# A change to a kernel

A Trainium2 kernel in raw Bass. Each change is traced through the code before it is run; then its result is given, and at the end why.

## The inputs

The reference program's inputs, by name, type and shape:

~~~text
x: float32 [64, 64, 1024]
itok_B_8_3872: int32 [64]
itok_B_0_7: int32 [64]
itok_B_0_2: int32 [64]
condB_codebook: float32 [64]
L0_cond_log_dt: float32 [64]
L0_cond_C: float32 [64, 64, 2]
L0_cond_log_A_real: float32 [64, 64]
L0_cond_A_imag: float32 [64, 64]
L0_cond_D: float32 [64]
L1_cond_W: float32 [1024, 1024]
L1_cond_Wr: float32 [8, 1024]
L1_cond_A: float32 [8, 16, 1024]
L1_cond_B: float32 [8, 1024, 16]
L2_cond_W: float32 [1024, 1024]
L2_cond_lora_A: float32 [5, 1024, 32]
L2_cond_lora_B_w: float32 [1024, 32]
L3_cond_weight: float32 [1024, 1024]
L3_cond_scale_log: float32 [1024, 8, 1]
L3_cond_lora_A: float32 [64, 1024]
L3_cond_lora_B: float32 [1024, 64]
~~~

## The kernel

This version passes the check below. Parts that the changes do not touch are left out, as marked.

~~~python
from contextlib import ExitStack
import math
import concourse.bass as bass
from concourse import mybir
F32 = mybir.dt.float32
F32R = mybir.dt.float32r
I32 = mybir.dt.int32
U32 = mybir.dt.uint32
ALU = mybir.AluOpType
ACT = mybir.ActivationFunctionType
AX_X = mybir.AxisListType.X
P = 128
BANK = 512
# ... lines 14 to 17 left out
def resid_stack_kernel(nc, x, lengths, languages, labels, codebook, log_dt, C_ri, log_A_real, A_imag, D_skip,
                       W1, Wr, A_lang, B_lang, W2, A_lab, B_lab, W3, scale_log, A3_lora, B3_lora, out):
    B, H, L = x.shape
    N = A_imag.shape[1]
    NC = L // P
    E, R, _ = A_lang.shape
    ER = E * R
    NL, _, RL = A_lab.shape
    LR = NL * RL
    R3 = A3_lora.shape[0]
    K_CODES = codebook.shape[0]
    HB = 2
    TILES = H // HB
    SPAN = 32
    LOWC = ER + E + LR
    C_H, C_LOG, C_LOW = L, L + ER, L + ER + E
    MW = L + LOWC
    EW = L + ER
    KP = 2 * P
    PARTS = P // SPAN
    MULT = SPAN + 2 * PARTS + 2
    assert (B, N, ER, LR, HB * B, L // SPAN) == (64, 64, 128, 160, P, SPAN)
    MT = EW // P
    kpad = nc.dram_tensor("kpad", [H, 2, KP], F32, kind="Internal").ap()
    cursor = [(nc.sbuf_base + 31) // 32 * 32]
    def place(name, shape, dt, at=None):
        off = cursor[0] if at is None else at
        size = 4 * math.prod(shape[1:])
        t = nc.alloc_sbuf_tensor_at(name, shape, dt, offset=off)
        cursor[0] = off + (size + 31) // 32 * 32
        return t
    QUARTERS = 4
    QO = L // QUARTERS
    QT_TILES = QO // P
    QCOLS = QT_TILES * L
    ident = place("ident", [P, P], F32)
    iota = place("iota", [P, K_CODES], F32)
# ... lines 55 to 65 left out
    region_carry = cursor[0]
    QT = place("QT", [P, NC, EW], F32)
# ... lines 68 to 73 left out
    cursor[0] = after_lowrank
    Bw3 = place("Bw3", [P, NC, 3 * RL], F32)
    A3 = [place("A3a", [P, NC, QO], F32)]
    region_q = cursor[0]
# ... lines 78 to 92 left out
    E1 = place("E1", [P, NC, EW], F32, at=region_m)
    A2 = place("A2", [P, NC, L], F32)
    LA = place("LA", [P, NC, NL, RL], F32)
    W2s = place("W2s", [P, 2, L], F32)
    B3s = place("B3s", [2 * R3, L], F32R)
    A3hh = place("A3hh", [2 * R3, L], F32R)
    A3lo = place("A3lo", [2 * R3, L], F32R)
    assert cursor[0] <= region_carry, (cursor[0], region_carry)
    A3.append(place("A3b", [P, NC, QO], F32, at=region_lowrank))
    m32 = place("m32", [P, 2, QO], F32)
# ... lines 103 to 110 stand in the diff
    turns = place("turns", [P, H, MULT], F32)
    rem = place("rem", [P, H, MULT], F32)
# ... lines 113 to 119 left out
    Kl = place("Kl", [H, P], F32R)
    assert cursor[0] <= region_q + 4 * (5 * QCOLS + 2 * 1024)
# ... lines 122 to 137 stand in the diff
    len_f = place("len_f", [P, B], F32)
    ids_i = place("ids_i", [P, 2], I32)
    ids_f = place("ids_f", [P, 2], F32)
    lidx = place("lidx", [P, NC, B], F32)
    zpad = place("zpad", [H, 2, P], F32)
    cbw = place("cbw", [P, 4, K_CODES], F32)
# ... lines 144 to 149 stand in the diff
    at_quant2, at_quant3 = (region_q + 4 * (n * QCOLS + 2 * 1024) for n in (5, 6))
    X = place("X", [P, HB, HB * NC, SPAN], F32, at=at_quant2)
    XT = place("XT", [P, HB, HB * NC, SPAN], F32)
    assert cursor[0] <= at_quant3
    QB = place("QB", [P, HB, PARTS, SPAN], F32, at=at_quant3)
# ... lines 155 to 170 left out
    SL_ROWS = NC // HB
# ... lines 172 to 182 left out
    with ExitStack() as ctx:
        bank = [ctx.enter_context(nc.psum_tensor(f"bank{n}", [P, BANK], F32)) for n in range(8)]
        def sem(name):
            return ctx.enter_context(nc.semaphore(name))
        ld_kgen, ld_codes, ld_ids, ld_d = sem("ld_kgen"), sem("ld_codes"), sem("ld_ids"), sem("ld_d")
        ld_b3, ld_a3, ld_rank, ld_blang, ld_la = sem("ld_b3"), sem("ld_a3"), sem("ld_rank"), sem("ld_blang"), sem("ld_la")
        ld_w1, ld_scale = [sem(f"ld_w1_block{it}") for it in range(NC)], sem("ld_scale")
# ... lines 190 to 197 stand in the diff
        tab_rem, tab_sin, tab_pow, tab_out = sem("tab_rem"), sem("tab_sin"), sem("tab_pow"), sem("tab_out")
# ... lines 199 to 205 stand in the diff
        passed = {e: sem(f"waits_passed_{e}") for e in ("dve", "pool")}
        def hold(eng, name):
# ... lines 208 to 227 stand in the diff
        M_LAST = mno["m", LAST_Q, 0]
        KERN_IN = 6
# ... lines 230 to 233 left out
        def stage(j):
            return bank[jobno[j] % 2]
        def m_parts(q, mt):
            cols = slice(q * QO, (q + 1) * QO)
# ... lines 238 to 272 left out
        with nc.Block() as block:
            @block.sync
            def _(sp):
# ... lines 276 to 285 left out
                def load_within(i):
                    sp.wait_ge(t0_done, HB * i)
                    load_toep(i)
                def load_w2(ot):
                    sp.dma_start(W2s[:, ot % 2, :], W2[ot * P:(ot + 1) * P, :]).then_inc(ld_w2[ot % 2], 16)
# ... lines 291 to 319 stand in the diff
                for it in range(NC):
                    sp.dma_start(LA[:, it, :, :], A_lab[:, it * P:(it + 1) * P, :].rearrange("l i r -> i l r")).then_inc(ld_la, 16)
                def next_w3(q):
# ... lines 323 to 331 stand in the diff
                    next_w3(q)
                sp.wait_ge(stage_full, jobno["a3", 2, 3] + 1)
# ... lines 334 to 359 left out
            def _(pool):
# ... lines 361 to 386 left out
                def c_lo(i):
                    pool.wait_ge(ch_done, i + 1)
                    pool.tensor_tensor(Cl[:, :, :].rearrange("p h (k m) -> p h k m", k=PARTS), QC[:, :, :, :],
                                       Ch[:, :, :].bitcast(F32).rearrange("p h (k m) -> p h k m", k=PARTS), ALU.subtract).then_inc(cl_done, 1)
                n_step = [0]
                def step(ins):
                    n_step[0] += 1
# ... lines 394 to 399 stand in the diff
                pool.wait_ge(a3_pad, 1)
# ... lines 401 to 411 stand in the diff
                    step(pool.tensor_tensor(out, nx[:, 6, 0:w], b, ALU.add))
                def e1_diagonal(it):
                    pool.wait_ge(ld_w1[it], 16)
                    d = E1[:, it, it * P:(it + 1) * P]
                    pool.tensor_tensor(d, d, ident[:, :], ALU.add).then_inc(e1_ready, 1)
                def a2_diagonal(it):
                    pool.wait_ge(stage_free, jobno[("w2t", it, it // 4)] + 1)
                    d = A2[:, it, it * P:(it + 1) * P]
                    pool.tensor_tensor(d, d, ident[:, :], ALU.add).then_inc(a2_ready, 1)
                t = [nx[:, n, :] for n in range(6)]
# ... lines 422 to 456 stand in the diff
                madd(rem_n, turn_n, -TWO_PI[1], rem_n)
# ... lines 458 to 472 stand in the diff
                    if j == ("lap", MT - 1):
                        pool.wait_ge(lowrank_hi, 3)
                        pool.tensor_tensor(Ml[:, :, C_H:C_LOW], AT[:, :, :], Mh[:, :, C_H:C_LOW].bitcast(F32), ALU.subtract).then_inc(lowrank_lo, 1)
                        pool.tensor_tensor(Ml[:, :, C_LOW:MW], LAp[:, 0:NC, :], Mh[:, :, C_LOW:MW].bitcast(F32), ALU.subtract).then_inc(lowrank_lo, 1)
# ... lines 477 to 483 left out
                    elif name == "m":
# ... lines 485 to 487 left out
                        rows, hi, lo = m_parts(q, mt)
                        if mt == MT:
                            rows = slice(2 * RL, 3 * RL)
# ... lines 491 to 521 left out
            def _(pe):
# ... lines 523 to 592 left out
                def tile(i, next1, next2, next3, first=False):
# ... lines 594 to 611 left out
                        state_transpose(i + 3)
# ... lines 613 to 619 stand in the diff
                    for n in range(count):
                        last = one(stage(j), n)
                    last.then_inc(stage_full, 1)
                def scale_t():
                    pe.wait_ge(ld_scale, 16)
                    several(("scale",), NC, lambda ps, g: pe.transpose(ps[:, g * NC:(g + 1) * NC], scale8[:, g::NC], ident[0:NC, 0:NC]))
# ... lines 626 to 637 stand in the diff
                    factors = ((B3s[:, o:o + P], A3hh[:, cols]), (B3s[:, o:o + P], A3lo[:, cols]))
                    several(("delta", q, n), 2, lambda ps, m: pe.matmul(ps[:, :], *factors[m], start=(m == 0), stop=(m == 1)))
                def w2t(ot, half):
# ... lines 641 to 648 left out
                def codes():
# ... lines 650 to 655 left out
                def at(g):
# ... lines 657 to 660 left out
                def wrt():
                    several(("wrt",), NC, lambda ps, c: pe.transpose(ps[:, c * E:(c + 1) * E], Wr_nat[:, c * P:(c + 1) * P], ident[0:E, 0:E]))
                def qt0(part):
                    if part == 0:
                        pe.wait_ge(a2_ready, 1)
                        pe.wait_ge(stage_free, jobno[("w2t", 0, 1)] + 1)
# ... lines 667 to 688 stand in the diff
                    several(("lap", mt), NC, lambda ps, it: pe.matmul(
# ... lines 690 to 696 left out
                def kern(part):
# ... lines 698 to 701 left out
                    for h in range(part * H // 4, (part + 1) * H // 4):
                        last = pe.matmul(bank[2][0:SPAN, PARTS * h:PARTS * (h + 1)], Vt[:, h, :], X1T[:, h, 0:PARTS], start=True, stop=True)
# ... lines 704 to 757 left out
            def _(act):
# ... lines 759 to 839 left out
                def step(ins):
                    n_step[0] += 1
                    ins.then_inc(act_step, 1)
                    act.wait_ge(act_step, n_step[0])
# ... lines 844 to 846 left out
                def sines(k):
                    act.wait_ge(tab_rem, k + 1)
                    rows = slice(k * HH, (k + 1) * HH)
# ... lines 850 to 856 left out
                def state_columns():
# ... lines 858 to 862 left out
                    for hh, rows in enumerate((lo_n, hi_n)):
                        for n, (t, scale) in enumerate(((pow_r, 1.0), (pow_i, 1.0), (pow_i, -1.0))):
                            last = act.activation(coef[rows, :, :, n], t[rows, hh:H:HB, C_CHUNK:MULT], ACT.Copy, scale=scale)
                    last.then_inc(cols_ready, 1)
                def kernel_rows():
# ... lines 868 to 875 stand in the diff
                    step(act.activation(nat[:, 4, :], nat[:, 3, :], ACT.Sin, scale=0.5))
                    step(act.activation(nat[:, 5, :], nat[:, 3, :], ACT.Abs))
                    act.activation(nat[:, 6, :], nat[:, 5, :], ACT.Sin, bias=half_pi[0:H, 0:1], scale=-0.5).then_inc(nat_sin, 1)
                def init_quarter(q):
                    act.activation(qq[q][:, :, :].rearrange("p t k -> p (t k)"), cb[:, 0:1].to_broadcast([P, QCOLS]), ACT.Copy).then_inc(quant_init, 1)
                for j in order:
                    name, *which = j
# ... lines 883 to 897 stand in the diff
                        q, n = which
# ... lines 899 to 912 stand in the diff
                        take(j, tabs[:, :, :], stage(j)[:, 0:4 * H].rearrange("p (q h) -> p q h", q=4))
                    elif name == "at":
                        g = which[0]
# ... lines 916 to 936 stand in the diff
                        if mt == MT - 1:
                            act.wait_ge(stage_free, jobno[j] + 1)
                            act.activation(Mh[:, :, C_H:C_LOW], AT[:, :, :], ACT.Copy).then_inc(lowrank_hi, 1)
                            act.activation(Mh[:, :, C_LOW:MW], LAp[:, 0:NC, :], ACT.Copy).then_inc(lowrank_hi, 1)
# ... lines 941 to 946 left out
                    else:
                        q, mt = which
                        n = mno[j]
                        rows, hi, _ = m_parts(q, mt)
# ... lines 951 to 997 left out
            def _(dve):
# ... lines 999 to 1057 left out
                    def step(ins):
                        done[0] += 1
                        ins.then_inc(gate_step, 1)
                        dve.wait_ge(gate_step, GATE_STEPS * i + done[0])
# ... lines 1062 to 1139 left out
                def step(ins):
                    n_step[0] += 1
                    ins.then_inc(dve_step, 1)
                    dve.wait_ge(dve_step, n_step[0])
                def exp_to(dst, src, rows, w):
                    t = [ex[0:rows, n, 0:w] for n in range(6)]
                    bits = ex_bits[0:rows, 0:w]
                    step(dve.tensor_scalar(t[0], src, -87.0, 88.0, ALU.max, ALU.min))
                    step(dve.tensor_scalar(t[1], t[0], 1.0 / math.log(2.0), MAGIC, ALU.mult, ALU.add))
                    step(dve.tensor_scalar(t[2], t[1], MAGIC, None, ALU.subtract))
                    step(dve.scalar_tensor_tensor(t[3], t[2], -LN2_HI, t[0], ALU.mult, ALU.add))
                    step(dve.scalar_tensor_tensor(t[4], t[2], -LN2_LO, t[3], ALU.mult, ALU.add))
                    step(dve.tensor_scalar(t[5], t[4], 1.0 / math.factorial(7), None, ALU.mult))
                    for n in range(6, 0, -1):
                        step(dve.scalar_tensor_tensor(t[5], t[5], 1.0 / math.factorial(n), t[4], ALU.add, ALU.mult))
                    step(dve.tensor_scalar(t[5], t[5], 1.0, None, ALU.add))
                    step(dve.tensor_scalar(bits, t[2], 127.0, float(1 << 23), ALU.add, ALU.mult))
                    step(dve.tensor_tensor(dst, t[5], bits.bitcast(F32), ALU.mult))
# ... lines 1158 to 1175 left out
                while s >= 1:
                    mid, below, above = (tau[:, a:a + K_CODES - 2 * s + 1:2 * s] for a in (s, 0, 2 * s))
# ... lines 1178 to 1183 stand in the diff
                s = 1
                while s < K_CODES:
                    step(dve.tensor_copy(b[:, 0:s], a[:, 0:s]))
                    step(dve.tensor_tensor(b[:, s:], a[:, s:], a[:, 0:K_CODES - s], ALU.add))
                    a, b = b, (w2 if b is w1 else w1)
                    s *= 2
# ... lines 1190 to 1199 stand in the diff
                step(dve.reciprocal(inv_scale3[:, :, :], scale3[:, :, :]))
                dve.wait_ge(ld_ids, 80)
                step(dve.tensor_copy(len_f[:, :], len_i[:, :]))
                step(dve.tensor_tensor(mask[:, :, :], lidx[:, :, :], len_f[:, :].unsqueeze(1).broadcast_to([P, NC, B]), ALU.is_lt))
                step(dve.tensor_copy(ids_f[:, :], ids_i[:, :]))
                step(dve.tensor_scalar(langbias[:, :], iota[:, 0:E], ids_f[:, 0:1], 5.0, ALU.is_equal, ALU.mult))
                dve.tensor_scalar(labsel[:, :], iota[:, 0:NL], ids_f[:, 1:2], None, ALU.is_equal).then_inc(early_done, 1)
# ... lines 1207 to 1254 stand in the diff
                step(dve.tensor_copy(held[:, 0:1], cb[:, 0:1]))
                step(dve.tensor_copy(held[:, 1:K_CODES], kept_code[:, 0:K_CODES - 1]))
# ... lines 1257 to 1263 left out
                def rise_from(k, at, vf, qf):
                    k = nc.s_assert_within(k, 0, K_CODES - 1, skip_runtime_bounds_check_because="k is below n_kept")
                    assert n_ch == 2
                    for c in range(n_ch):
                        dve.wait_ge(dve_step, at - 1 + c)
                        dve.tensor_scalar(step_t[:, c, :], vf[:, c * CH:(c + 1) * CH], kept_tau[:, bass.ds(k, 1)], rise[:, bass.ds(k, 1)],
                                          ALU.is_gt, ALU.mult).then_inc(dve_step, 1)
                    for c in range(n_ch):
# ... lines 1272 to 1277 stand in the diff
                    tiles = slice(q * QT_TILES, (q + 1) * QT_TILES)
                    vf, df, qf = (t[:, :, :].rearrange("p t k -> p (t k)") for t in (vq, dq[q % 2], qq[q]))
# ... lines 1280 to 1288 left out
                    base = n_step[0]
# ... lines 1290 to 1308 left out
                        dve.tensor_tensor(qq[q][:, t, :], qq[q][:, t, :], vq[:, t, :], ALU.add).then_inc(v_used, 1)
# ... lines 1310 to 1315 stand in the diff
                    rows = slice(half * HH, (half + 1) * HH)
# ... lines 1317 to 1325 left out
                for half in range(2):
                    rows = slice(half * HH, (half + 1) * HH)
                    sine, cosine, mag = theta[:, rows, :], turns[:, rows, :], expo[:, rows, :]
# ... lines 1329 to 1407 left out
~~~

## The check

Each version is built for the chip and then run in the instruction-level simulator with its race detector on. The run must end, and the outputs must be finite and agree with the reference within bounds. A version can fail by a data race, a semaphore race, a deadlock, NaN or inf, wrong values, a read of memory that it has not written, or a refusal by the build. The simulator fills memory that was never written with NaN and refuses most reads of bytes that still belong to an earlier tile.

## Change 1, to the kernel above

~~~diff
--- before.py
+++ after.py
@@ -103,8 +103,7 @@
     assert cursor[0] <= after_lowrank
     scale8 = place("scale8", [NC, P * NC], F32, at=region_q + 4 * (4 * QCOLS + 2 * 1024))
     B3n = place("B3n", [P, NC, R3], F32, at=region_q + 4 * (5 * QCOLS + 2 * 1024))
-    B3raw = place("B3raw", [2 * R3, L], F32, at=region_q + 4 * (6 * QCOLS + 2 * 1024))
-    A3raw = place("A3raw", [2 * R3, L], F32)
+    A3raw = place("A3raw", [2 * R3, L], F32, at=region_q + 4 * (6 * QCOLS + 2 * 1024))
     HH = H // 2
     C_U, C_W, C_CHUNK = slice(SPAN, SPAN + PARTS), slice(SPAN + PARTS, SPAN + 2 * PARTS), SPAN + 2 * PARTS
     theta = place("theta", [P, H, MULT], F32, at=region_q)
@@ -122,16 +121,7 @@
     at_turns, at_expo = region_q + 4 * H * MULT, region_q + 12 * H * MULT
     toep = place("toep", [P, HB, 2, P], F32R, at=at_turns)
     Vt = place("Vt", [P, H, SPAN], F32, at=region_q - 4 * NC * QO)
-    nat = place("nat", [H, 16, N], F32, at=region_carry + 4 * 2 * EW)
-    logs = place("logs", [H, 1 + N], F32)
-    exps = place("exps", [H, 1 + N], F32)
-    c_in = place("c_in", [H, N, 2], F32)
-    nat4 = place("nat4", [H, 4, 2 * N], F32)
-    ex = place("ex", [P, 6, H], F32)
-    ex_bits = place("ex_bits", [P, H], I32)
-    nx = place("nx", [H, 7, 1 + N], F32)
-    nx_bits = place("nx_bits", [H, 1 + N], I32)
-    A_nat = place("A_nat", [P, L], F32)
+    A_nat = place("A_nat", [P, L], F32, at=region_carry + 4 * 2 * EW)
     Wr_nat = place("Wr_nat", [E, L], F32)
     BwIn = place("BwIn", [P, NC, RL], F32)
     len_i = place("len_i", [P, B], I32)
@@ -144,6 +134,16 @@
     cbs = place("cbs", [P, 4], F32)
     codesT = place("codesT", [K_CODES, 3, P], F32)
     sel = place("sel", [K_CODES, K_CODES], F32)
+    cursor[0] = max(cursor[0], region_carry + 4 * 5 * EW)
+    nat = place("nat", [H, 16, N], F32)
+    logs = place("logs", [H, 1 + N], F32)
+    exps = place("exps", [H, 1 + N], F32)
+    c_in = place("c_in", [H, N, 2], F32)
+    nat4 = place("nat4", [H, 4, 2 * N], F32)
+    ex = place("ex", [P, 6, H], F32)
+    ex_bits = place("ex_bits", [P, H], I32)
+    nx = place("nx", [H, 7, 1 + N], F32)
+    nx_bits = place("nx_bits", [H, 1 + N], I32)
     assert cursor[0] <= region_carry + 4 * NC * EW
     CB = NC * B
     SB = CB - B
@@ -190,8 +190,8 @@
         ld_c = sem("ld_c")
         ld_w2, ld_w3 = [sem("ld_w2a"), sem("ld_w2b")], [sem(f"ld_w3_tile{t}") for t in range(QT_TILES)]
         kpad_stored = sem("kpad_stored")
-        consts_ready, pool_step, bw_ready, e1_ready, a2_ready = (
-            sem("consts_ready"), sem("pool_step"), sem("bw_ready"), sem("e1_ready"), sem("a2_ready"))
+        ident_ready, consts_ready, pool_step, bw_ready, e1_ready, a2_ready = (
+            sem("ident_ready"), sem("consts_ready"), sem("pool_step"), sem("bw_ready"), sem("e1_ready"), sem("a2_ready"))
         dve_step, act_step, stage_full, stage_free = sem("dve_step"), sem("act_step"), sem("stage_full"), sem("stage_free")
         places_ready, sel_ready, early_done = sem("places_ready"), sem("sel_ready"), sem("early_done")
         nat_rem, nat_sin, nat4_ready = sem("nat_rem"), sem("nat_sin"), sem("nat4_ready")
@@ -199,7 +199,7 @@
         exp_ready, exp_done, cols_ready, a3_pad = sem("exp_ready"), sem("exp_done"), sem("cols_ready"), sem("a3_pad")
         kern_full, kern_taken, kernT_full = sem("kern_full"), sem("kern_taken"), sem("kernT_full")
         kf_ready, kh_ready, kl_ready = sem("kf_ready"), sem("kh_ready"), sem("kl_ready")
-        b3_hi, b3_lo = sem("b3_hi"), sem("b3_lo")
+        b3t_full, b3_hi, b3_lo, qt0_full = sem("b3t_full"), sem("b3_hi"), sem("b3_lo"), sem("qt0_full")
         quant_init, quant_done, v_used = sem("quant_init"), sem("quant_done"), sem("v_used")
         qt_full, qt_free, a3_ready = sem("qt_full"), sem("qt_free"), sem("a3_ready")
         m_full, m_taken, m_lo, lowrank_hi, lowrank_lo = sem("m_full"), sem("m_taken"), sem("m_lo"), sem("lowrank_hi"), sem("lowrank_lo")
@@ -208,20 +208,21 @@
             eng.sem_inc(passed[name], 1)
         def deltas(q):
             return [("delta", q, n) for n in range(2 * QT_TILES)]
-        order = [("scale",), ("b3t", 0), ("b3t", 1), ("w2t", 0, 0), ("w2t", 0, 1), ("qt0", 0), ("codesT",)] + deltas(0)
-        order += [("qt0", 1), ("codes",)]
-        between = {1: [("nat4",), ("at", 0), ("at", 1), ("wrt",)] + deltas(1)[:2], 2: deltas(1)[2:], 5: deltas(2)[:2], 6: deltas(2)[2:]}
-        for kt in range(NC):
+        order = [("w2t", 0, 0), ("w2t", 0, 1), ("scale",), ("b3t", 0), ("b3t", 1), ("qt0", 0)] + deltas(0)
+        order += [("codesT",), ("qt0", 1), ("codes",), ("w2t", 1, 0), ("w2t", 1, 1)]
+        order += [("qt", 1, 0), ("qt", 0, 1), ("w2t", 2, 0), ("w2t", 2, 1), ("qt", 1, 1), ("at", 0), ("at", 1), ("wrt",)] + deltas(1)[:2]
+        between = {2: deltas(1)[2:], 4: [("nat4",)], 5: deltas(2)[:2], 6: deltas(2)[2:]}
+        for kt in range(2, NC):
             if kt + 1 < NC:
                 order += [("w2t", kt + 1, 0), ("w2t", kt + 1, 1)]
-            order += [("qt", kt)] + between.get(kt, [])
+            order += [("qt", kt, 0), ("qt", kt, 1)] + between.get(kt, [])
         order += deltas(3)[:2] + [("a3", 0, n) for n in range(4)] + [("lap", mt) for mt in range(MT)] + deltas(3)[2:]
         for q in range(QUARTERS):
             for mt in range(MT + 1):
                 order += [("m", q, mt)]
                 if q + 1 < QUARTERS and mt in (3, 5, 7, 8):
                     order += [("a3", q + 1, (3, 5, 7, 8).index(mt))]
-        jobs = [j for j in order if j[0] not in ("qt0", "qt", "m")]
+        jobs = [j for j in order if j[0] not in ("b3t", "qt0", "qt", "m")]
         jobno = {j: n for n, j in enumerate(jobs)}
         mno = {j: n for n, j in enumerate(j for j in order if j[0] == "m")}
         LAST_Q = QUARTERS - 1
@@ -291,29 +292,29 @@
                 def load_w3(q, t):
                     sp.dma_start(vq[:, t, :], W3[q * QO + t * P:q * QO + (t + 1) * P, :]).then_inc(ld_w3[t], 16)
                 sp.dma_start(cb[:, :], bass.AP(codebook.tensor, 0, [[0, P], [1, K_CODES]])).then_inc(ld_codes, 16)
-                sp.dma_start(logs[:, 0:1], log_dt.rearrange("(h a) -> h a", a=1)).then_inc(ld_kgen, 16)
-                sp.dma_start(logs[:, 1:1 + N], log_A_real).then_inc(ld_kgen, 16)
-                sp.dma_start(nat[:, 0, :], A_imag).then_inc(ld_kgen, 16)
-                sp.dma_start(B3n[:, :, :], B3_lora.rearrange("(p t) r -> p t r", t=NC)).then_inc(ld_b3, 16)
                 sp.dma_start(scale8[:, :], scale_log.rearrange("(t p) g a -> t (p g a)", p=P)).then_inc(ld_scale, 16)
-                for n in range(2):
-                    sp.dma_start(A3raw[n * R3:(n + 1) * R3, :], A3_lora).then_inc(ld_a3, 16)
-                load_w2(0)
-                sp.dma_start(c_in[:, :, :], C_ri).then_inc(ld_c, 16)
+                for it in range(NC):
+                    sp.dma_start(E1[:, it, 0:L], W1[it * P:(it + 1) * P, :]).then_inc(ld_w1[it], 16)
+                for t in range(QT_TILES):
+                    load_w3(0, t)
+                load_w2(1)
                 sp.dma_start(len_i[:, :], bass.AP(lengths.tensor, 0, [[0, P], [1, B]])).then_inc(ld_ids, 16)
                 for hh in range(HB):
                     rows = slice(hh * B, (hh + 1) * B)
                     sp.dma_start(ids_i[rows, 0:1], languages.rearrange("(b a) -> b a", a=1)).then_inc(ld_ids, 16)
                     sp.dma_start(ids_i[rows, 1:2], labels.rearrange("(b a) -> b a", a=1)).then_inc(ld_ids, 16)
-                load_w2(1)
+                def next_w2(ot):
+                    sp.wait_ge(stage_full, jobno[("w2t", ot - 2, 1)] + 1)
+                    load_w2(ot)
+                next_w2(2)
                 for it in range(NC):
                     sp.dma_start(E1[:, it, L:EW].rearrange("p (e r) -> p e r", e=E),
                                  B_lang[:, it * P:(it + 1) * P, :].rearrange("e o r -> o e r")).then_inc(ld_blang, 16)
-                for t in range(QT_TILES):
-                    load_w3(0, t)
+                sp.dma_start(c_in[:, :, :], C_ri).then_inc(ld_c, 16)
                 sp.dma_start(A_nat[:, :], A_lang.rearrange("e r d -> (e r) d")).then_inc(ld_rank, 16)
                 sp.dma_start(Wr_nat[:, :], Wr).then_inc(ld_rank, 16)
                 sp.dma_start(BwIn[:, :, :], B_lab.rearrange("(t p) r -> p t r", p=P)).then_inc(ld_rank, 16)
+                next_w2(3)
                 sp.wait_ge(consts_ready, 1)
                 sp.dma_start(kpad[:, :, 0:P], zpad[:, :, :]).then_inc(kpad_stored, 16)
                 sp.dma_start(Drow[:, :], D_skip.rearrange("(a h) -> a h", a=1)).then_inc(ld_d, 16)
@@ -323,9 +324,8 @@
                     for t in range(QT_TILES):
                         sp.wait_ge(v_used, QT_TILES * (q - 1) + t + 1)
                         load_w3(q, t)
-                for ot in range(2, NC):
-                    sp.wait_ge(stage_full, jobno[("w2t", ot - 2, 1)] + 1)
-                    load_w2(ot)
+                for ot in range(4, NC):
+                    next_w2(ot)
                     if ot == 5:
                         next_w3(1)
                 for q in range(2, QUARTERS):
@@ -394,6 +394,8 @@
                     ins.then_inc(pool_step, 1)
                     pool.wait_ge(pool_step, n_step[0])
                 step(pool.memset(ident[:, :], 0.0))
+                pool.affine_select(out=ident[:, :], in_=ident[:, :], compare_op=ALU.not_equal, fill=1.0, base=0,
+                                   pattern=[[-1, P]], channel_multiplier=1).then_inc(ident_ready, 1)
                 step(pool.memset(half_pi[:, :], math.pi / 2))
                 step(pool.memset(zpad[:, :, :], 0.0))
                 pool.memset(A3lo[R3:, :].bitcast(F32), 0.0).then_inc(a3_pad, 1)
@@ -401,11 +403,12 @@
                 for t, pattern, base, multiplier in ((mrow[:, 0:SPAN], [[1, SPAN]], 0, 0), (mrow[:, C_U], [[SPAN, PARTS]], 0, 0),
                                                      (mrow[:, C_W], [[-SPAN, PARTS]], P - SPAN + 1, 0),
                                                      (mrow[:, C_CHUNK:MULT], [[P, 2]], P, 0),
-                                                     (iota[:, :], [[1, K_CODES]], 0, 0), (lidx[:, :, :], [[P, NC], [0, B]], 0, 1)):
+                                                     (iota[:, :], [[1, K_CODES]], 0, 0)):
                     pool.iota(t, pattern=pattern, base=base, channel_multiplier=multiplier, allow_small_or_imprecise_dtypes=True)
-                pool.affine_select(out=ident[:, :], in_=ident[:, :], compare_op=ALU.not_equal, fill=1.0, base=0,
-                                   pattern=[[-1, P]], channel_multiplier=1).then_inc(consts_ready, 1)
+                pool.iota(lidx[:, :, :], pattern=[[P, NC], [0, B]], base=0, channel_multiplier=1,
+                          allow_small_or_imprecise_dtypes=True).then_inc(consts_ready, 1)
                 pool.wait_ge(consts_ready, 1)
+                pool.wait_ge(ident_ready, 1)
                 def madd(out, a, scale, b):
                     w = out.shape[1]
                     step(pool.tensor_scalar(nx[:, 6, 0:w], a, scale, None, ALU.mult))
@@ -422,35 +425,42 @@
                 def poly(n):
                     step(pool.tensor_scalar(t[5], t[5], 1.0 / math.factorial(n), None, ALU.add))
                     step(pool.tensor_tensor(t[5], t[5], t[4], ALU.mult))
+                e1_diagonal(0)
+                a2_diagonal(0)
+                e1_diagonal(1)
+                pool.wait_ge(e1_ready, 2)
+                pool.wait_ge(a2_ready, 1)
                 pool.wait_ge(ld_kgen, 48)
                 step(pool.tensor_scalar(t[0], logs[:, :], -87.0, 88.0, ALU.max, ALU.min))
                 step(pool.tensor_scalar(t[1], t[0], 1.0 / math.log(2.0), MAGIC, ALU.mult, ALU.add))
                 step(pool.tensor_scalar(t[2], t[1], MAGIC, None, ALU.subtract))
+                e1_diagonal(2)
+                pool.wait_ge(e1_ready, 3)
                 madd(t[3], t[2], -LN2_HI, t[0])
                 madd(t[4], t[2], -LN2_LO, t[3])
-                e1_diagonal(0)
-                pool.wait_ge(e1_ready, 1)
-                step(pool.tensor_scalar(t[5], t[4], 1.0 / math.factorial(7), None, ALU.mult))
-                for n in (6, 5, 4):
-                    poly(n)
-                e1_diagonal(1)
-                a2_diagonal(0)
-                e1_diagonal(2)
-                pool.wait_ge(e1_ready, 3)
-                pool.wait_ge(a2_ready, 1)
-                for n in (3, 2, 1):
-                    poly(n)
                 e1_diagonal(3)
                 pool.wait_ge(e1_ready, 4)
+                step(pool.tensor_scalar(t[5], t[4], 1.0 / math.factorial(7), None, ALU.mult))
+                poly(6)
+                e1_diagonal(4)
+                pool.wait_ge(e1_ready, 5)
+                poly(5)
+                poly(4)
+                e1_diagonal(5)
+                pool.wait_ge(e1_ready, 6)
+                poly(3)
+                poly(2)
+                e1_diagonal(6)
+                pool.wait_ge(e1_ready, 7)
+                poly(1)
                 step(pool.tensor_scalar(t[5], t[5], 1.0, None, ALU.add))
+                e1_diagonal(7)
+                pool.wait_ge(e1_ready, 8)
                 step(pool.tensor_scalar(nx_bits[:, :], t[2], 127.0, float(1 << 23), ALU.add, ALU.mult))
                 step(pool.tensor_tensor(exps[:, :], t[5], nx_bits[:, :].bitcast(F32), ALU.mult))
                 dt, dtA_re, dtA_im, rem_n, turn_n = exps[:, 0:1], nat[:, 1, :], nat[:, 2, :], nat[:, 3, :], nat[:, 7, :]
                 step(pool.tensor_scalar(dtA_re, exps[:, 1:1 + N], dt, -1.0, ALU.mult, ALU.mult))
                 step(pool.tensor_scalar(dtA_im, nat[:, 0, :], dt, None, ALU.mult))
-                e1_diagonal(4)
-                e1_diagonal(5)
-                pool.wait_ge(e1_ready, 6)
                 step(pool.tensor_scalar(turn_n, dtA_im, 1.0 / (2 * math.pi), MAGIC, ALU.mult, ALU.add))
                 step(pool.tensor_scalar(turn_n, turn_n, MAGIC, None, ALU.subtract))
                 madd(rem_n, turn_n, -TWO_PI[0], dtA_im)
@@ -458,15 +468,14 @@
                 step(pool.tensor_scalar(turn_n, turn_n, -TWO_PI[2], None, ALU.mult))
                 pool.tensor_tensor(rem_n, rem_n, turn_n, ALU.add).then_inc(nat_rem, 1)
                 pool.wait_ge(nat_rem, 1)
-                e1_diagonal(6)
-                e1_diagonal(7)
                 a2_diagonal(1)
                 pool.wait_ge(ld_blang, 16 * NC)
                 pool.tensor_scalar(E1[:, :, L:EW], E1[:, :, L:EW], 2.0, None, ALU.mult).then_inc(e1_ready, 1)
+                a2_diagonal(2)
                 pool.wait_ge(ld_rank, 48)
                 for n in range(3):
                     pool.tensor_scalar(Bw3[:, :, n * RL:(n + 1) * RL], BwIn[:, :, :], 0.5, None, ALU.mult).then_inc(bw_ready, 1)
-                for it in range(2, NC):
+                for it in range(3, NC):
                     a2_diagonal(it)
                 for j in order:
                     name, *which = j
@@ -613,7 +622,7 @@
                     if next2:
                         within(i + 2, 1)
                     low_out(i)
-                pe.wait_ge(consts_ready, 1)
+                pe.wait_ge(ident_ready, 1)
                 def several(j, count, one):
                     if jobno[j] >= 2:
                         pe.wait_ge(stage_free, jobno[j] - 1)
@@ -626,12 +635,13 @@
                 def b3t(g):
                     if g == 0:
                         pe.wait_ge(ld_b3, 16)
-                    several(("b3t", g), 4, lambda ps, n: pe.transpose(
-                        ps[0:R3, n * P:(n + 1) * P], B3n[:, 4 * g + n, :], ident[:, :]))
+                    for n in range(4):
+                        last = pe.transpose(bank[5 + g][0:R3, n * P:(n + 1) * P], B3n[:, 4 * g + n, :], ident[:, :])
+                    last.then_inc(b3t_full, 1)
                 def delta(q, n):
                     t, half = n // 2, n % 2
                     if q == 0 and n == 0:
-                        pe.wait_ge(b3_lo, 2)
+                        pe.wait_ge(b3_lo, 3)
                         pe.wait_ge(a3_pad, 1)
                     o = (q * QT_TILES + t) * P
                     cols = slice(half * BANK, (half + 1) * BANK)
@@ -667,22 +677,25 @@
                     for it in range(part * NC // 2, (part + 1) * NC // 2):
                         pe.wait_ge(e1_ready, it + 1)
                         for n in range(2):
-                            pe.matmul(bank[2 + n][:, :], A2[:, it, 0:P], E1[:, it, n * BANK:(n + 1) * BANK], start=(it == 0), stop=(it == NC - 1))
-                def qt(kt):
-                    pe.wait_ge(a2_ready, kt + 1)
-                    pe.wait_ge(stage_free, jobno[("w2t", kt, 1)] + 1)
-                    if kt >= 2:
-                        pe.wait_ge(qt_free, kt - 1)
+                            last = pe.matmul(bank[2 + n][:, :], A2[:, it, 0:P], E1[:, it, n * BANK:(n + 1) * BANK],
+                                             start=(it == 0), stop=(it == NC - 1))
+                    if part == 1:
+                        last.then_inc(qt0_full, 1)
+                def qt(kt, part):
+                    if part == 0:
+                        pe.wait_ge(a2_ready, kt + 1)
+                        pe.wait_ge(stage_free, jobno[("w2t", kt, 1)] + 1)
+                        if kt >= 2:
+                            pe.wait_ge(qt_free, kt - 1)
+                    elif kt == 0:
+                        pe.wait_ge(e1_ready, NC + 1)
                     s = 2 + 3 * (kt % 2)
-                    for n, (a, b) in enumerate(((0, BANK), (BANK, L), (L, EW))):
-                        if kt == 0 and a < L:
-                            continue
-                        if kt == 0:
-                            pe.wait_ge(e1_ready, NC + 1)
+                    for n, (a, b) in (((0, (0, BANK)), (1, (BANK, L))), ((2, (L, EW)),))[part]:
                         for it in range(NC):
                             last = pe.matmul(bank[s + n][:, 0:b - a], A2[:, it, kt * P:(kt + 1) * P], E1[:, it, a:b],
                                              start=(it == 0), stop=(it == NC - 1))
-                    last.then_inc(qt_full, 1)
+                    if part == 1:
+                        last.then_inc(qt_full, 1)
                 def lap(mt):
                     if mt == 0:
                         pe.wait_ge(ld_la, 16 * NC)
@@ -868,8 +881,13 @@
                     act.activation(Vt[lo_n, :, :], pow_r[lo_n, :, 0:SPAN], ACT.Copy)
                     act.activation(Vt[hi_n, :, :], pow_i[hi_n, :, 0:SPAN], ACT.Copy).then_inc(cols_ready, 1)
                 lo_n, hi_n = slice(0, N), slice(N, 2 * N)
-                for it in range(NC):
-                    act.dma_start(E1[:, it, 0:L], W1[it * P:(it + 1) * P, :]).then_inc(ld_w1[it], 16)
+                act.dma_start(W2s[:, 0, :], W2[0:P, :]).then_inc(ld_w2[0], 16)
+                act.dma_start(B3n[:, :, :], B3_lora.rearrange("(t p) r -> p t r", p=P)).then_inc(ld_b3, 16)
+                for n in range(2):
+                    act.dma_start(A3raw[n * R3:(n + 1) * R3, :], A3_lora).then_inc(ld_a3, 16)
+                act.dma_start(logs[:, 0:1], log_dt.rearrange("(h a) -> h a", a=1)).then_inc(ld_kgen, 16)
+                act.dma_start(logs[:, 1:1 + N], log_A_real).then_inc(ld_kgen, 16)
+                act.dma_start(nat[:, 0, :], A_imag).then_inc(ld_kgen, 16)
                 def nat_sine():
                     act.wait_ge(nat_rem, 1)
                     act.wait_ge(consts_ready, 1)
@@ -883,15 +901,10 @@
                     if name == "scale":
                         take(j, scale3[:, :, :].rearrange("p t g -> p g t"), stage(j)[:, 0:NC * NC].rearrange("p (g t) -> p g t", t=NC))
                     elif name == "b3t":
-                        blocks = slice(4 * which[0], 4 * which[0] + 4)
-                        act.wait_ge(stage_full, jobno[j] + 1)
-                        for rows in (slice(0, R3), slice(R3, 2 * R3)):
-                            last = act.activation(B3raw[rows, :].rearrange("r (p t) -> r t p", t=NC)[:, blocks, :],
-                                                  stage(j)[0:R3, :].rearrange("r (t p) -> r t p", t=4), ACT.Copy, scale=0.5)
-                        last.then_inc(stage_free, 1)
-                        if which[0] == 1:
-                            act.wait_ge(stage_free, jobno[j] + 1)
-                            act.activation(B3s[:, :], B3raw[:, :], ACT.Copy).then_inc(b3_hi, 1)
+                        g = which[0]
+                        act.wait_ge(b3t_full, g + 1)
+                        act.activation(B3s[0:R3, g * BANK:(g + 1) * BANK], bank[5 + g][0:R3, :], ACT.Copy, scale=0.5).then_inc(b3_hi, 1)
+                        if g == 1:
                             act.wait_ge(ld_a3, 32)
                             act.activation(A3hh[:, :], A3raw[:, :], ACT.Copy).then_inc(b3_hi, 1)
                     elif name == "delta":
@@ -899,14 +912,12 @@
                         if n == 0 and q >= 2:
                             act.wait_ge(quant_done, q - 1)
                         take(j, dq[q % 2][:, n // 2, n % 2 * BANK:(n % 2 + 1) * BANK], stage(j)[:, :])
-                        if (q, n) == (0, 2 * QT_TILES - 1):
-                            nat_sine()
-                            init_quarter(0)
                     elif name == "w2t":
                         ot, half = which
                         take(j, A2[:, 4 * half:4 * half + 4, ot * P:(ot + 1) * P], stage(j)[:, :].rearrange("p (t k) -> p t k", t=4))
                     elif name == "codesT":
                         take(j, codesT[:, :, :], stage(j)[0:K_CODES, 0:3 * P].rearrange("p (n k) -> p n k", n=3))
+                        init_quarter(0)
                     elif name == "codes":
                         take(j, steps[:, :, :], stage(j)[:, 0:2 * K_CODES].rearrange("p (n k) -> p n k", n=2))
                     elif name == "nat4":
@@ -916,21 +927,29 @@
                         take(j, AT[:, 4 * g:4 * g + 4, 0:ER], stage(j)[:, :].rearrange("p (c e) -> p c e", c=4))
                     elif name == "wrt":
                         take(j, AT[:, :, ER:ER + E], stage(j)[:, 0:NC * E].rearrange("p (c e) -> p c e", c=NC))
+                    elif name == "qt0":
+                        if which[0] == 1:
+                            act.wait_ge(qt0_full, 1)
+                            act.activation(QT[:, 0, 0:BANK], bank[2][:, :], ACT.Copy)
+                            act.activation(QT[:, 0, BANK:L], bank[3][:, :], ACT.Copy)
                     elif name == "qt":
-                        kt = which[0]
+                        kt, part = which
+                        if part == 0:
+                            continue
                         if kt == 2:
                             act.wait_ge(bw_ready, 3)
                             act.wait_ge(kpad_stored, 16)
                             act.wait_ge(early_done, 1)
                         s = 2 + 3 * (kt % 2)
                         act.wait_ge(qt_full, kt + 1)
-                        act.activation(QT[:, kt, 0:BANK], bank[s][:, :], ACT.Copy)
-                        act.activation(QT[:, kt, BANK:L], bank[s + 1][:, :], ACT.Copy)
+                        if kt > 0:
+                            act.activation(QT[:, kt, 0:BANK], bank[s][:, :], ACT.Copy)
+                            act.activation(QT[:, kt, BANK:L], bank[s + 1][:, :], ACT.Copy)
                         act.activation(QT[:, kt, L:EW], bank[s + 2][:, 0:ER], ACT.Copy).then_inc(qt_free, 1)
+                        if kt == 1:
+                            nat_sine()
                         if kt in (3, 4, 6):
                             init_quarter((3, 4, 6).index(kt) + 1)
-                    elif name == "qt0":
-                        pass
                     elif name == "lap":
                         mt = which[0]
                         take(j, LAp[:, mt, :], stage(j)[:, 0:LR])
@@ -1178,6 +1197,13 @@
                     step(dve.tensor_tensor(mid, mid, below, ALU.max))
                     step(dve.tensor_tensor(mid, mid, above, ALU.min))
                     s //= 2
+                for g in range(2):
+                    cols = slice(g * BANK, (g + 1) * BANK)
+                    dve.wait_ge(b3_hi, g + 1)
+                    dve.scalar_tensor_tensor(B3s[R3:2 * R3, cols], bank[5 + g][0:R3, :], 0.5, B3s[0:R3, cols].bitcast(F32),
+                                             ALU.mult, ALU.subtract).then_inc(b3_lo, 1)
+                dve.wait_ge(b3_hi, 3)
+                dve.tensor_tensor(A3lo[0:R3, :], A3raw[0:R3, :], A3hh[0:R3, :].bitcast(F32), ALU.subtract).then_inc(b3_lo, 1)
                 step(dve.tensor_tensor(w0, tau[:, 1:K_CODES + 1], tau[:, 0:K_CODES], ALU.is_gt))
                 step(dve.memset(w0[:, 0:1], 0.0))
                 a, b = w0, w1
@@ -1190,10 +1216,6 @@
                 step(dve.tensor_tensor(places, a, w0, ALU.mult))
                 step(dve.tensor_copy(n_steps[:, :], a[0:1, K_CODES - 1:K_CODES]))
                 dve.tensor_scalar(places, places, 1.0, None, ALU.subtract).then_inc(places_ready, 1)
-                for n, (lo_part, raw, hi_part) in enumerate(((B3s[R3:2 * R3, :], B3raw[R3:2 * R3, :], B3s[R3:2 * R3, :]),
-                                                             (A3lo[0:R3, :], A3raw[0:R3, :], A3hh[0:R3, :]))):
-                    dve.wait_ge(b3_hi, n + 1)
-                    dve.tensor_tensor(lo_part, raw, hi_part.bitcast(F32), ALU.subtract).then_inc(b3_lo, 1)
                 dve.wait_ge(stage_free, jobno[("scale",)] + 1)
                 flat = scale3[:, :, :].rearrange("p t g -> p (t g)")
                 exp_to(flat, flat, P, NC * NC)
@@ -1207,48 +1229,6 @@
                 dve.wait_ge(stage_free, jobno[("codesT",)] + 1)
                 dve.wait_ge(consts_ready, 1)
                 dve.tensor_scalar(sel[:, :], iota[0:K_CODES, :], codesT[:, 0, 0:1], None, ALU.is_equal).then_inc(sel_ready, 1)
-                dve.wait_ge(ld_kgen, 48)
-                dve.wait_ge(ld_c, 16)
-                dve.wait_ge(nat_rem, 1)
-                eA, Aim, dtA_re, dtA_im = exps[:, 1:1 + N], nat[:, 0, :], nat[:, 1, :], nat[:, 2, :]
-                exp_to(nat[:, 8, :], dtA_re, H, N)
-                dve.wait_ge(nat_sin, 1)
-                sh, ch, mag = nat[:, 4, :], nat[:, 6, :], nat[:, 8, :]
-                step(dve.scalar_tensor_tensor(nat[:, 9, :], sh, -2.0, sh, ALU.mult, ALU.mult))
-                step(dve.scalar_tensor_tensor(nat[:, 9, :], nat[:, 9, :], 1.0, mag, ALU.add, ALU.mult))
-                step(dve.tensor_scalar(nat[:, 9, :], nat[:, 9, :], 1.0, None, ALU.subtract))
-                step(dve.scalar_tensor_tensor(nat[:, 10, :], sh, 2.0, ch, ALU.mult, ALU.mult))
-                step(dve.tensor_tensor(nat[:, 10, :], nat[:, 10, :], mag, ALU.mult))
-                Er, Ei, Cr, Ci = nat[:, 9, :], nat[:, 10, :], c_in[:, :, 0], c_in[:, :, 1]
-                num_r, num_i, t0, t1, t2 = (nat[:, k, :] for k in (11, 12, 13, 14, 15))
-                step(dve.tensor_tensor(t0, Cr, Er, ALU.mult))
-                step(dve.tensor_tensor(t1, Ci, Ei, ALU.mult))
-                step(dve.tensor_tensor(num_r, t0, t1, ALU.subtract))
-                step(dve.tensor_tensor(t0, Cr, Ei, ALU.mult))
-                step(dve.tensor_tensor(t1, Ci, Er, ALU.mult))
-                step(dve.tensor_tensor(num_i, t0, t1, ALU.add))
-                step(dve.tensor_tensor(t0, eA, eA, ALU.mult))
-                step(dve.tensor_tensor(t1, Aim, Aim, ALU.mult))
-                step(dve.tensor_tensor(t0, t0, t1, ALU.add))
-                step(dve.reciprocal(t2, t0))
-                step(dve.tensor_tensor(t0, num_i, Aim, ALU.mult))
-                step(dve.tensor_tensor(t1, num_r, eA, ALU.mult))
-                step(dve.tensor_tensor(t0, t0, t1, ALU.subtract))
-                lo_n, hi_n = slice(0, N), slice(N, 2 * N)
-                step(dve.scalar_tensor_tensor(nat4[:, 2, lo_n], t0, 2.0, t2, ALU.mult, ALU.mult))
-                step(dve.scalar_tensor_tensor(nat4[:, 3, hi_n], t0, -2.0, t2, ALU.mult, ALU.mult))
-                step(dve.tensor_tensor(t0, num_r, Aim, ALU.mult))
-                step(dve.tensor_tensor(t1, num_i, eA, ALU.mult))
-                step(dve.tensor_tensor(t0, t0, t1, ALU.add))
-                step(dve.scalar_tensor_tensor(nat4[:, 3, lo_n], t0, 2.0, t2, ALU.mult, ALU.mult))
-                step(dve.scalar_tensor_tensor(nat4[:, 2, hi_n], t0, 2.0, t2, ALU.mult, ALU.mult))
-                for s in range(2):
-                    cols = slice(s * N, (s + 1) * N)
-                    step(dve.tensor_copy(nat4[:, 0, cols], dtA_re))
-                    last = dve.tensor_copy(nat4[:, 1, cols], dtA_im)
-                    if s == 0:
-                        step(last)
-                last.then_inc(nat4_ready, 1)
                 dve.wait_ge(stage_free, jobno[("codes",)] + 1)
                 kept_tau, kept_code = steps[:, 0, :], steps[:, 1, :]
                 held = step_t[:, 0, 0:K_CODES]
@@ -1272,6 +1252,49 @@
                         cols = slice(c * CH, (c + 1) * CH)
                         dve.wait_ge(dve_step, at + c + 1)
                         dve.tensor_tensor(qf[:, cols], qf[:, cols], step_t[:, c, :], ALU.add).then_inc(dve_step, 1)
+                def nat_rest():
+                    dve.wait_ge(ld_kgen, 48)
+                    dve.wait_ge(ld_c, 16)
+                    dve.wait_ge(nat_rem, 1)
+                    eA, Aim, dtA_re, dtA_im = exps[:, 1:1 + N], nat[:, 0, :], nat[:, 1, :], nat[:, 2, :]
+                    exp_to(nat[:, 8, :], dtA_re, H, N)
+                    dve.wait_ge(nat_sin, 1)
+                    sh, ch, mag = nat[:, 4, :], nat[:, 6, :], nat[:, 8, :]
+                    step(dve.scalar_tensor_tensor(nat[:, 9, :], sh, -2.0, sh, ALU.mult, ALU.mult))
+                    step(dve.scalar_tensor_tensor(nat[:, 9, :], nat[:, 9, :], 1.0, mag, ALU.add, ALU.mult))
+                    step(dve.tensor_scalar(nat[:, 9, :], nat[:, 9, :], 1.0, None, ALU.subtract))
+                    step(dve.scalar_tensor_tensor(nat[:, 10, :], sh, 2.0, ch, ALU.mult, ALU.mult))
+                    step(dve.tensor_tensor(nat[:, 10, :], nat[:, 10, :], mag, ALU.mult))
+                    Er, Ei, Cr, Ci = nat[:, 9, :], nat[:, 10, :], c_in[:, :, 0], c_in[:, :, 1]
+                    num_r, num_i, t0, t1, t2 = (nat[:, k, :] for k in (11, 12, 13, 14, 15))
+                    step(dve.tensor_tensor(t0, Cr, Er, ALU.mult))
+                    step(dve.tensor_tensor(t1, Ci, Ei, ALU.mult))
+                    step(dve.tensor_tensor(num_r, t0, t1, ALU.subtract))
+                    step(dve.tensor_tensor(t0, Cr, Ei, ALU.mult))
+                    step(dve.tensor_tensor(t1, Ci, Er, ALU.mult))
+                    step(dve.tensor_tensor(num_i, t0, t1, ALU.add))
+                    step(dve.tensor_tensor(t0, eA, eA, ALU.mult))
+                    step(dve.tensor_tensor(t1, Aim, Aim, ALU.mult))
+                    step(dve.tensor_tensor(t0, t0, t1, ALU.add))
+                    step(dve.reciprocal(t2, t0))
+                    step(dve.tensor_tensor(t0, num_i, Aim, ALU.mult))
+                    step(dve.tensor_tensor(t1, num_r, eA, ALU.mult))
+                    step(dve.tensor_tensor(t0, t0, t1, ALU.subtract))
+                    lo_n, hi_n = slice(0, N), slice(N, 2 * N)
+                    step(dve.scalar_tensor_tensor(nat4[:, 2, lo_n], t0, 2.0, t2, ALU.mult, ALU.mult))
+                    step(dve.scalar_tensor_tensor(nat4[:, 3, hi_n], t0, -2.0, t2, ALU.mult, ALU.mult))
+                    step(dve.tensor_tensor(t0, num_r, Aim, ALU.mult))
+                    step(dve.tensor_tensor(t1, num_i, eA, ALU.mult))
+                    step(dve.tensor_tensor(t0, t0, t1, ALU.add))
+                    step(dve.scalar_tensor_tensor(nat4[:, 3, lo_n], t0, 2.0, t2, ALU.mult, ALU.mult))
+                    step(dve.scalar_tensor_tensor(nat4[:, 2, hi_n], t0, 2.0, t2, ALU.mult, ALU.mult))
+                    for s in range(2):
+                        cols = slice(s * N, (s + 1) * N)
+                        step(dve.tensor_copy(nat4[:, 0, cols], dtA_re))
+                        last = dve.tensor_copy(nat4[:, 1, cols], dtA_im)
+                        if s == 0:
+                            step(last)
+                    last.then_inc(nat4_ready, 1)
                 per = 2 * n_ch
                 groups = QT_TILES * NC
                 for q in range(QUARTERS):
@@ -1310,6 +1333,8 @@
                     dve.wait_ge(v_used, QT_TILES * (q + 1))
                     step(dve.tensor_tensor(qg, qg, scale_g, ALU.mult))
                     dve.tensor_tensor(qf, qf, df, ALU.add).then_inc(quant_done, 1)
+                    if q == 0:
+                        nat_rest()
                 dve.wait_ge(quant_done, QUARTERS)
                 dve.wait_ge(stage_full, jobno[("a3", 1, 3)] + 1)
                 def angles(half):
~~~

### Trace

1. Hunks in order.
- Placement: `B3raw` removed, `A3raw` takes its offset; `A_nat` now starts at QT row 2; `nat`…`nx_bits` move to QT row 5 or later.
- New semaphores `ident_ready`, `b3t_full`, `qt0_full`.
- `order` rewritten; `qt` split in parts; `b3t` leaves `jobs`.
- SP: W1 loads move here; kgen, B3, A3 and W2[0] loads leave; `next_w2`.
- Pool: `affine_select` earlier; diagonals reordered.
- PE: first wait on `ident_ready`; `b3t` writes `bank[5 + g]`; `b3_lo` wait 3; `qt0_full`; `qt(kt, part)`.
- ACT: loads; `B3s` upper half from PSUM; `qt0` evacuation; `nat_sine` after kt 1; `init_quarter(0)` after `codesT`.
- DVE: low parts computed earlier; nat block becomes `nat_rest()` after quarter 0.

2. Job numbers. QT_TILES is 2 if NC = 8, so four deltas per quarter. Jobs: w2t(0,0)=0, w2t(0,1)=1, scale=2, delta0=3..6, codesT=7, codes=8, w2t1=9,10, w2t2=11,12, at=13,14, wrt=15, delta(1,0..1)=16,17, w2t3=18,19, delta(1,2..3)=20,21, w2t4=22,23, w2t5=24,25, nat4=26. `qt_full` rises at (qt,0,1), (qt,1,1), (qt,2,1) in that order, so `act.wait_ge(qt_full, kt + 1)` still matches. `qt_free` rises once per kt. `b3_hi` totals 3 and `b3_lo` totals 3, matching `pe.wait_ge(b3_lo, 3)`.

3. Banks 5 and 6, first use. PE writes them in `b3t`, ACT reads after `b3t_full >= g + 1`, DVE reads after `b3_hi >= g + 1`, so the two readers of one bank never overlap. While DVE reads bank 5, ACT reads bank 6. The next PE write is (qt,1,0) with s = 5. It follows delta(0,0), where PE waited `b3_lo >= 3`. That wait closes the reuse.

4. Banks 2 and 3, new early read. ACT reads them after `qt0_full >= 1`. (qt,0,1) has s = 2, n = 2 and writes bank 4 only. The rewrite at (qt,2,0) waits `qt_free >= 1`, raised by the bank 4 copy issued after the two `qt0` copies on ACT. The Trainium skill, "PSUM — Partial Sum Buffer", gives ScalarE a strict FIFO queue, so that increment trails both reads.

5. The new DVE operand. `dve.scalar_tensor_tensor(B3s[R3:2 * R3, cols], bank[5 + g][0:R3, :], 0.5, B3s[0:R3, cols].bitcast(F32), ...)` has one PSUM input and one SBUF input, both from partition 0, so there is no pair of SBUF inputs with different starts. The output starts at R3, where the old ACT copy also shifted a partition-0 source. It writes an F32R tile as the removed `lo_part` did. R3 is `A3_lora.shape[0]`, which is 64 by the input list. `B3s[0:R3, cols]` is written by ACT before `b3_hi`. The DMA layout `(t p) r -> p t r` puts row t·128+p at column (4g+n)·128+p, the natural order that `delta` slices with `o`.

6. QT overlay. `A_nat` and its followers begin at row 2; ACT's kt == 2 copy waits `bw_ready`, `kpad_stored`, `early_done`. `A_nat` and `Wr_nat` are read by jobs 13–15, which ACT takes before (qt,2,1). `codesT` and `sel` are consumed by job 8. Rows 0 and 1 hold nothing of the `A_nat` group or the nat group. The nat group lies at row 5 or above; ACT takes job 26 (nat4), placed after (qt,4,1), before it writes row 5. The PE function for nat4 is left out, so its `nat4_ready` wait is not quoted. `ex` now overlaps rows 5–7, whose copies come later; any later `exp_to` caller is in unprinted lines. The nat group needs 4096+288+288+512+2048 bytes, plus `ex` (24·H), `ex_bits`, `nx` and `nx_bits`; with H = 64 about 10.9 KiB against three rows of 4608 bytes = 13824. Exact: 7232+1536+256+1824+288 = 11136, which fits if the earlier group ends no more than 2688 bytes into row 5.

7. Deadlock walk on Pool. e1_diagonal(0) needs W1 block 0 (SP, no prior wait). a2_diagonal(0) needs `stage_free >= 1`, from job 0, which needs W2[0] loaded by ACT at its start and `ident_ready`. a2_diagonal(1) needs job 9 taken, then `ld_blang`. SP issues B_lang after `next_w2(2)`, waiting `stage_full >= 2`, met early. PE (qt,0,1) waits `e1_ready >= 9`, given by the ×2 op after a2_diagonal(1). a2_diagonal(2) needs `stage_free >= 12`, job 11, which PE issues right after (qt,0,1). No cycle. SP's `next_w2(3)` waits `stage_full >= 11` after the `ld_rank` loads are issued, so jobs 13–15 are not starved.

8. Deadlock walk on DVE and ACT. `nat_sine` runs after kt 1's copy and waits `nat_rem`, raised by Pool before a2_diagonal(1). DVE's `nat_rest` follows quarter 0, which needs `quant_init` (after job 7), W3 tiles, jobs 3–8. PE's nat4 at job 26 depends on nothing that DVE needs later. SP `next_w3(1)` waits `v_used` from quarter 0, and W2[6] follows it; job w2t(6) comes after nat4. No cycle appears.

9. W2 slot counts. Slot 0 gets blocks 0 (ACT queue), 2, 4, 6; each later load waits on the transposes of the block before, so only one DMA per `ld_w2` semaphore is in flight, as the Trainium skill, "DMA: Bandwidth & Descriptors", requires. `ld_kgen` gets 48 and is waited at 48 only.

10. Same-engine neighbours on Pool. The `affine_select` follows a stepped memset, and Pool waits `ident_ready` before the diagonals. `consts_ready` now rides the last `iota` (`lidx`); the earlier iotas carried no increment in either version, and completion order across Q7 cores is per core in order. a2_diagonal(1), the ×2 op and a2_diagonal(2) touch disjoint bytes. The ×2 op writes `E1[:, :, L:EW]`, while the diagonals write columns below L. `e1_ready` reaches 8 and is waited on before the ninth increment. `a2_ready` increments 2 and 3 come without a Pool wait between, but the third is gated by job 11, which PE issues only after passing `a2_ready >= 2`.

11. What did PE lose by waiting on `ident_ready`? Any PE read of another constant would be in unprinted lines. What did ACT lose? The `b3t` waits on `stage_full`, replaced by `b3t_full`. `init_quarter(0)` formerly followed `nat_sine`; it reads `cb`, now covered through job 7, whose input derives from DVE's work on the codebook. It writes `qq[0]`, whose placement is left out. The DVE low-part block reads `A3raw` after `b3_hi >= 3`, which follows ACT's `ld_a3 >= 32`. The moved `A3raw` sits under the last quarter buffer, initialised at kt 6, long after `b3_lo`.

12. Weighing. No printed line shows an unordered access, a miscount or a cycle. The riskiest new access is PE's rewrite of banks 5 and 6 at (qt,1,0) after two engines read them, closed by `pe.wait_ge(b3_lo, 3)`; next is the QT row 5 copy over the nat group, ordered by the nat4 job. The remaining exposure lies in overlays whose placements are not printed, where a race would be the likeliest fault. The forecast is a pass.

Verdict before the run: it passes the check (chance of passing: 57 in 100).

### Result

The version failed with a data race.

~~~text
RaceCondition: Single-core race (core 0)
READ(lidx_114) without proper synchronization with prior op WRITE(lidx_114) which is Pool instruction #16, but this READ is only synchronized with Pool instructions through #7.
Prior Instruction I-1075 :  PL Iota out=[dt.float32@lidx_114_set:[[512, 128], [1, 512]]] pattern=[[128, 8], [0, 64]] base=0 channel_multiplier=1  update:S[consts_ready]++1
Current Instruction I-3899 : DVE TensorTensor wait:S[dve_step]>=54 out=[dt.int32@mask_51_set:[[512, 128], [1, 512]]] in=[dt.float32@lidx_114_set:[[512, 128], [1, 512]], dt.float32@len_f_111_set:[[64, 128], [0, 8], [1, 64]]] op=AluOpType.is_lt  update:S[dve_step]++1
~~~

## Trying a fix

DVE's `ALU.is_lt` for `mask` reads `lidx`, written by Pool instruction #16, while DVE is ordered only behind Pool through #7. The lines before that read wait on `ld_ids` and DVE's own steps, never on `consts_ready`. Before the change, `pe.wait_ge(consts_ready, 1)` preceded every transpose, so DVE's waits on `b3_hi` and on the "scale" job's `stage_free` carried that order. Replacing it with `pe.wait_ge(ident_ready, 1)` cut the chain, because `affine_select` now runs before the iotas. DVE's own `consts_ready` wait stands only before `sel`, after `mask`, `langbias` and `labsel`. DVE must wait before `mask`; this also covers the two `iota` reads behind it. Restoring PE's wait would undo the early start. `nat_sine` and SP's `zpad` store already wait themselves.

~~~diff
--- before.py
+++ after.py
@@ -1222,4 +1222,5 @@
                 step(dve.reciprocal(inv_scale3[:, :, :], scale3[:, :, :]))
                 dve.wait_ge(ld_ids, 80)
+                dve.wait_ge(consts_ready, 1)
                 step(dve.tensor_copy(len_f[:, :], len_i[:, :]))
                 step(dve.tensor_tensor(mask[:, :, :], lidx[:, :, :], len_f[:, :].unsqueeze(1).broadcast_to([P, NC, B]), ALU.is_lt))
~~~

The increment rides the `lidx` iota, the last constant write in Pool's order, so DVE is then behind #16 and every earlier iota. Pool reaches it without waiting for DVE, so no cycle arises, and no count or placement changes. The remaining risk is a second race over overlays or DVE reads in left-out lines, hidden because the run stopped here; the printed orders for banks, `B3s` and the QT rows hold, so a pass is more likely than not. Chance of passing: 77 in 100.

The patched version passed the check.

The pass confirms that this one wait orders the `lidx` read, and no second fault showed. The wait cures the race, though the patched version was not run on a chip. It gives up only the freedom of DVE's block to start before the iotas end, and the later wait before `sel` becomes redundant. The cause's "wait on `ld_ids` and DVE's own steps" leaves out the waits on `b3_hi` and `dve.wait_ge(stage_free, jobno[("scale",)] + 1)`, which stand before the read too; in the changed version they reach back only to `ident_ready`.

## Why change 1 failed

The rule comes from the Trainium skill, "Trainium Architecture — The Big Picture": engines run in parallel and are ordered only by semaphores. PE's old first wait had protected these lines through DVE's later waits. Three memsets and five iotas separate the `affine_select` from the `lidx` iota, which fits the message. On a chip the hazard is real: nothing stops DVE forming a wrong `mask`.

The trace in hindsight. Step 11 asked "What did PE lose by waiting on `ident_ready`?" and answered only for PE's own reads, as if PE's wait served PE alone. No step visited the DVE block printed after `dve.wait_ge(ld_ids, 80)`. Step 10 noted that `consts_ready` "now rides the last `iota` (`lidx`)" and listed none of its readers.

Step 6's `ex` lies in rows 6 and 7, not rows 5 to 7. Step 12's "No printed line shows an unordered access" was false.

To carry over. When an engine's wait is swapped for a semaphore raised earlier, list every buffer the old semaphore covered and every later read or write of it on any engine, and find for each the wait that still orders it; accesses downstream may have relied on the old wait transitively.
